# A change to a kernel

A Trainium2 kernel in raw Bass. Each change is traced through the code before it is run; then its result is given, and at the end why.

## The inputs

From the reference program:

~~~python
kernel_name = 'mk_rec_standalone_d1_rec_r8_06926e'
_drawn_inputs = setup_inputs
def setup_inputs(seed: int=0):
    np.random.seed(seed)
    _w = jnp.asarray
    def _rec_inputs():
        import jax
        import jax.numpy as jnp
        _rk = jax.random.key(seed)
        r_inputs = -0.000292821 + 1.00034 * jax.random.normal(jax.random.fold_in(_rk, 1), (1024, 32, 64), jnp.float32)
        return r_inputs
    r_inputs = _rec_inputs()
    def _L0_rec_setup():
        import jax, jax.numpy as jnp
        import numpy as np
        B, F_SIZE, DIM = (256, 32, 64)
        LAYER_SIZES = (128, 128)
        def _cin_forward(inputs, Ws, bs):
            batch, _, dim = inputs.shape
            x0 = inputs
            h = inputs
            finals = []
            n_layers = len(Ws)
            for i in range(n_layers):
                H = h.shape[1]
                M = x0.shape[1]
                z = jnp.einsum('bhd,bmd->bhmd', h, x0).reshape(batch, H * M, dim)
                out = jnp.einsum('bcd,oc->bod', z, Ws[i]) + bs[i][None, :, None]
                out = jax.nn.relu(out)
                size = Ws[i].shape[0]
                if i != n_layers - 1:
                    h = out[:, :size // 2, :]
                    finals.append(out[:, size // 2:, :])
                else:
                    finals.append(out)
            result = jnp.concatenate(finals, axis=1)
            return jnp.sum(result, axis=-1)
        key = jax.random.key(seed)
        k1, k2, k3 = jax.random.split(key, 3)
        inputs = jax.random.normal(k1, (B, F_SIZE, DIM), dtype=jnp.float32)
        W0 = jax.random.normal(k2, (128, F_SIZE * F_SIZE), dtype=jnp.float32) * 0.03
        b0 = jnp.zeros((128,), dtype=jnp.float32)
        W1 = jax.random.normal(k3, (128, 64 * F_SIZE), dtype=jnp.float32) * 0.03
        b1 = jnp.zeros((128,), dtype=jnp.float32)
        return {'inputs': inputs, 'W0': W0, 'b0': b0, 'W1': W1, 'b1': b1}
    _L0_rec_all = _L0_rec_setup()
    _L0_rec_in = {k: v for k, v in _L0_rec_all.items() if k in ('W0', 'b0', 'W1', 'b1')}
    del _L0_rec_all
    return {'r_inputs': r_inputs, 'L0_rec_W0': _L0_rec_in['W0'], 'L0_rec_b0': _L0_rec_in['b0'], 'L0_rec_W1': _L0_rec_in['W1'], 'L0_rec_b1': _L0_rec_in['b1']}
def setup_inputs(seed=0):
    import zlib
    import numpy as np
    out = dict(_drawn_inputs(seed))
    spreads = {'L0_rec_b0': (0.0, 0.1), 'L0_rec_b1': (0.0, 0.1)}
    factors = {}
    for name, (base, spread) in spreads.items():
        noise = np.random.default_rng([zlib.crc32(name.encode()), seed]).standard_normal(out[name].shape)
        drawn = base * np.exp(spread * noise) if base else spread * noise
        out[name] = jnp.asarray(drawn.astype(out[name].dtype))
    for name, factor in factors.items():
        out[name] = (out[name] * factor).astype(out[name].dtype)
    return out
~~~

## The kernel

This version passes the check below.

~~~python
from contextlib import ExitStack
import concourse.bass as bass
from concourse import mybir
F32 = mybir.dt.float32
F32R = mybir.dt.float32r
ALU = mybir.AluOpType
ACT = mybir.ActivationFunctionType
AX_X = mybir.AxisListType.X
P = 128
N = 512
H = 64
DIM = 64
BPC = N // DIM
BODY = 4
LEAD = 3
RING = 4
GPC = 5
SPLIT1 = 3
SPLIT0 = 1
assert LEAD < BODY and (BODY * GPC) % RING == 0
PAIRS = 40
COPY1, COPY2, COPY3 = [(0, 0, 40)], [(40, 0, 24), (104, 24, 16)], [(64, 0, 40)]
def past(count, n):
    return not isinstance(count, int) or count >= n
def build(nc, fields, spread, w0, w0swap, w1, takes, b0, b1, outT):
    S = fields.shape[1]
    CHUNKS = S // N
    BATCH = S // DIM
    assert CHUNKS % BODY == 0
    with ExitStack() as ctx:
        def sb(name, shape, dt=F32):
            return ctx.enter_context(nc.sbuf_tensor(name, shape, dt))
        def ps(name, shape):
            return ctx.enter_context(nc.psum_tensor(name, shape, F32))
        def sem(name):
            return ctx.enter_context(nc.semaphore(name))
        qv = sb("qv", [P, BODY, 5, N])
        au = sb("au", [P, 2, 2, N])
        z = sb("z", [P, RING, 4, N])
        zh = sb("zh", [P, RING, SPLIT1, N], F32R)
        zl = sb("zl", [P, RING, SPLIT1, N], F32R)
        pair_h = sb("pair_h", [P, 2, N], F32R)
        pair_l = sb("pair_l", [P, N], F32R)
        h = sb("h", [H, 2, N])
        p_sb = sb("p_sb", [P, 2, 4, N])
        r1 = sb("r1", [P, N])
        staged_w1 = p_sb[:, 1].rearrange("p i n -> p (i n)").rearrange("p (s o) -> p s o", o=P)
        staged = z[:, RING - 1].rearrange("p s n -> p (s n)").rearrange("p (s o) -> p s o", o=P)
        staged_w0, staged_w0swap = staged[:, 0:5], staged[:, 5:10]
        w0f = sb("w0f", [P, 5, P])
        w0h = sb("w0h", [P, 5, P], F32R)
        w0l = sb("w0l", [P, 5, P], F32R)
        wuv_low = sb("wuv_low", [P, P])
        wuv = sb("wuv", [P, P], F32R)
        w1f = sb("w1f", [P, 4, P])
        w1h = sb("w1h", [P, 16, P], F32R)
        w1l = sb("w1l", [P, 16, P], F32R)
        takes_sb = sb("takes_sb", [P, 2])
        b0_sb = sb("b0_sb", [P, 1])
        b1_sb = sb("b1_sb", [P, 1])
        sum0 = sb("sum0", [P, BATCH + BODY * BPC])
        sum1 = sb("sum1", [P, BATCH])
        p_ps = ps("p_ps", [P, 4, N])
        au_ps = ps("au_ps", [P, 2, N])
        out0 = ps("out0", [P, N])
        out1 = ps("out1", [P, N])
        w0_loaded = sem("w0_loaded")
        w1_loaded = sem("w1_loaded")
        qv_loaded = [sem(f"qv_loaded{s}") for s in range(BODY)]
        au_loaded = [sem(f"au_loaded{s}") for s in range(BODY)]
        w0f_ready = sem("w0f_ready")
        w0h_ready = sem("w0h_ready")
        w0l_ready = sem("w0l_ready")
        w1h_ready = sem("w1h_ready")
        w1l_ready = sem("w1l_ready")
        au_ready = sem("au_ready")
        z_ready = sem("z_ready")
        zh_ready = sem("zh_ready")
        zl1_ready = sem("zl1_ready")
        zl0_ready = sem("zl0_ready")
        pair_ready = sem("pair_ready")
        pair_h_ready = sem("pair_h_ready")
        pair_l_ready = sem("pair_l_ready")
        group_done = sem("group_done")
        layer0_done = sem("layer0_done")
        h_ready = sem("h_ready")
        p_spread = [sem(f"p_spread{s}") for s in range(2)]
        p_ready = sem("p_ready")
        r1_ready = sem("r1_ready")
        sum0_ready = sem("sum0_ready")
        sum1_ready = sem("sum1_ready")
        stored = sem("stored")
        block = ctx.enter_context(nc.Block())
        def is_last(c, n=1):
            return isinstance(c, int) and c >= CHUNKS - n
        def leads(c):
            return LEAD + (min(c, CHUNKS - LEAD) if isinstance(c, int) else c)
        def group1(c, j):
            return 4 * c + leads(c) + j
        def slot1(c, k, j):
            return (group1(c, j) if isinstance(c, int) else k * GPC + LEAD + j) % RING
        def group0(c):
            return c if isinstance(c, int) and c < LEAD else c * GPC + 4 - 4 * LEAD
        def slot0(c, k):
            return (group0(c) if isinstance(c, int) else k * GPC + 4 - 4 * LEAD) % RING
        def run(eng, chunk):
            for k in range(BODY):
                chunk(k, k)
            with eng.Fori(BODY, CHUNKS - BODY, BODY) as base:
                for k in range(BODY):
                    chunk(base + k, k)
            for k in range(BODY):
                chunk(CHUNKS - BODY + k, k)
        def next_(k, n=1):
            return (k + n) % BODY
        @block.sync
        def _(sp):
            def load_au(c, k):
                if past(c, 2):
                    sp.wait_ge(au_ready, c - 1)
                sp.dma_start(au[:, k % 2], spread[0:2, :, bass.ds(c * N, N)].rearrange("a p n -> p a n")).then_inc(au_loaded[k], 16)
            def load_qv(c, k):
                if past(c, BODY):
                    sp.wait_ge(z_ready, (c - BODY) * GPC + LEAD + 4)
                sp.dma_start(qv[:, k, 0:4], bass.AP(fields.tensor, c * N, [[0, 16], [4 * S, 8], [S, 4], [1, N]])).then_inc(qv_loaded[k], 16)
                sp.dma_start(qv[:, k, 4], spread[2, :, bass.ds(c * N, N)]).then_inc(qv_loaded[k], 16)
            def spread_h(c, k):
                sp.wait_ge(h_ready, c + 1)
                for i in range(4):
                    sp.dma_start(p_sb[:, k % 2, i], h[i:H:4, k % 2].unsqueeze(1).to_broadcast([H // 4, 8, N])).then_inc(p_spread[k % 2], 16)
            def chunk(c, k):
                if not past(c, LEAD):
                    load_qv(c, k)
                if not is_last(c):
                    load_au(c + 1, next_(k))
                if isinstance(c, int) and c == 3:
                    sp.wait_ge(w1l_ready, 1)
                if past(c, 2):
                    spread_h(c - 2, next_(k, -2))
                if past(c, LEAD):
                    load_qv(c, k)
            sp.dma_start(staged_w0, w0).then_inc(w0_loaded, 16)
            sp.dma_start(staged_w0swap, w0swap).then_inc(w0_loaded, 16)
            load_au(0, 0)
            run(sp, chunk)
            spread_h(CHUNKS - 2, BODY - 2)
            spread_h(CHUNKS - 1, BODY - 1)
            sp.wait_ge(sum0_ready, CHUNKS)
            sp.wait_ge(sum1_ready, CHUNKS)
            sp.dma_start(outT[0:64, :], sum0[H:P, 0:BATCH]).then_inc(stored, 16)
            sp.dma_start(outT[64:192, :], sum1[:, :]).then_inc(stored, 16)
            sp.wait_ge(stored, 32)
        @block.scalar
        def _(act):
            act.dma_start(takes_sb[:], takes).then_inc(w0_loaded, 16)
            act.dma_start(b0_sb[:], b0).then_inc(w0_loaded, 16)
            def fetch(c, k):
                act.wait_ge(au_loaded[k], 16 * (c // BODY + 1))
                if past(c, 1):
                    act.wait_ge(pair_l_ready, 2 * c)
                nc.scalar.activation(au_ps[:], au[:, k % 2], ACT.Copy).then_inc(au_ready, 1)
            def high(group, slot, split):
                act.wait_ge(z_ready, group + 1)
                nc.scalar.activation(zh[:, slot, 0:split], z[:, slot, 0:split], ACT.Copy).then_inc(zh_ready, 1)
            def high1(c, k, i):
                high(group1(c, i), slot1(c, k, i), SPLIT1)
            def high0(c, k):
                high(group0(c), slot0(c, k), SPLIT0)
            def high_pair(c):
                act.wait_ge(pair_ready, c + 1)
                if past(c, 1):
                    act.wait_ge(layer0_done, c)
                nc.scalar.activation(pair_h[:], au_ps[:], ACT.Copy).then_inc(pair_h_ready, 1)
            def relu_h(c, k):
                act.wait_ge(layer0_done, c + 1)
                nc.scalar.activation(h[:, k % 2], out0[0:H], ACT.Relu, bias=b0_sb[0:H]).then_inc(h_ready, 1)
            def fetch_p(c, k, half):
                if half == 0:
                    act.wait_ge(p_spread[k % 2], 4 * 16 * (c // 2 + 1))
                if past(c, 1):
                    act.wait_ge(z_ready, group1(c - 1, 2 * half + 1) + 1)
                some = slice(2 * half, 2 * half + 2)
                nc.scalar.activation(p_ps[:, some], p_sb[:, k % 2, some], ACT.Copy).then_inc(p_ready, 1)
            def sums0(c):
                for b in range(BPC):
                    row = out0[H:P, b * DIM:(b + 1) * DIM]
                    last = nc.scalar.activation(row, row, ACT.Relu, bias=b0_sb[H:P],
                                                accum_out=sum0[H:P, bass.ds(c * BPC + b, 1)])
                last.then_inc(sum0_ready, 1)
            def relu1(c):
                act.wait_ge(group_done, group1(c, 3) + 1)
                if past(c, 1):
                    act.wait_ge(sum1_ready, c)
                nc.scalar.activation(r1[:], out1[:], ACT.Relu, bias=b1_sb[:]).then_inc(r1_ready, 1)
            fetch(0, 0)
            act.wait_ge(w0f_ready, 1)
            nc.scalar.activation(w0h[:], w0f[:], ACT.Copy).then_inc(w0h_ready, 1)
            high0(0, 0)
            high_pair(0)
            fetch(1, 1)
            high0(1, 1)
            relu_h(0, 0)
            high_pair(1)
            sums0(0)
            fetch(2, 2)
            high0(2, 2)
            act.wait_ge(w1_loaded, 3 * 16)
            nc.scalar.activation(w1h[:], staged_w1, ACT.Copy).then_inc(w1h_ready, 1)
            relu_h(1, 1)
            sums0(1)
            high_pair(2)
            fetch_p(0, 0, 0)
            fetch_p(0, 0, 1)
            def chunk(c, k):
                high1(c, k, 0)
                if not is_last(c, LEAD):
                    fetch(c + LEAD, next_(k, LEAD))
                if past(c, 1):
                    relu1(c - 1)
                high1(c, k, 1)
                if not is_last(c, 2):
                    relu_h(c + 2, next_(k, 2))
                if not is_last(c):
                    fetch_p(c + 1, next_(k), 0)
                high1(c, k, 2)
                high1(c, k, 3)
                if not is_last(c, 2):
                    sums0(c + 2)
                if not is_last(c, LEAD):
                    high0(c + LEAD, next_(k, LEAD))
                    high_pair(c + LEAD)
                if not is_last(c):
                    fetch_p(c + 1, next_(k), 1)
            run(act, chunk)
            relu1(CHUNKS - 1)
        @block.gpsimd
        def _(pool):
            pool.wait_ge(qv_loaded[0], 2 * 16)
            for dst, src in ((staged_w1, w1), (b1_sb[:], b1), (w1f[:], w1.rearrange("p (i j) o -> p i j o", i=4)[:, :, 3])):
                pool.dma_start(dst, src).then_inc(w1_loaded, 16)
            def chunk(c, k):
                for i in range(4):
                    slot = slot1(c, k, i)
                    pool.wait_ge(zh_ready, group1(c, i) + 1)
                    nc.gpsimd.tensor_tensor(zl[:, slot], z[:, slot, 0:SPLIT1], zh[:, slot].bitcast(F32), ALU.subtract).then_inc(zl1_ready, 1)
            run(pool, chunk)
        @block.vector
        def _(dve):
            def products0(c, k):
                slot = slot0(c, k)
                dve.wait_ge(qv_loaded[k], 2 * 16 * (c // BODY + 1))
                dve.wait_ge(au_ready, c + 1)
                if past(c, LEAD):
                    dve.wait_ge(group_done, group0(c) - RING + 1)
                nc.vector.tensor_tensor(z[:, slot, 0:3], au_ps[:, 0].unsqueeze(1).to_broadcast([P, 3, N]), qv[:, k, 0:3], ALU.mult).then_inc(z_ready, 1)
            def products_pair(c, k):
                dve.wait_ge(z_ready, group0(c) + 1)
                nc.vector.tensor_tensor(au_ps[:], au_ps[:], qv[:, k, 3:5], ALU.mult).then_inc(pair_ready, 1)
            def products1(c, k, i):
                slot = slot1(c, k, i)
                if i % 2 == 0:
                    dve.wait_ge(p_ready, 2 * c + i // 2 + 1)
                if past(group1(c, i), RING):
                    dve.wait_ge(group_done, group1(c, i) - RING + 1)
                nc.vector.tensor_tensor(z[:, slot], p_ps[:, i].unsqueeze(1).to_broadcast([P, 4, N]), qv[:, k, 0:4], ALU.mult).then_inc(z_ready, 1)
            def low0(c, k):
                slot = slot0(c, k)
                dve.wait_ge(zh_ready, group0(c) + 1)
                nc.vector.tensor_tensor(zl[:, slot, 0:SPLIT0], z[:, slot, 0:SPLIT0], zh[:, slot, 0:SPLIT0].bitcast(F32), ALU.subtract).then_inc(zl0_ready, 1)
            def low_pair(c):
                dve.wait_ge(pair_h_ready, c + 1)
                nc.vector.tensor_tensor(pair_h[64:64 + PAIRS, 1], au_ps[64:64 + PAIRS, 1], pair_h[64:64 + PAIRS, 1].bitcast(F32), ALU.subtract).then_inc(pair_l_ready, 1)
                nc.vector.tensor_tensor(pair_l[:], au_ps[:, 0], pair_h[:, 0].bitcast(F32), ALU.subtract).then_inc(pair_l_ready, 1)
            def sums1(c):
                dve.wait_ge(r1_ready, c + 1)
                nc.vector.tensor_reduce(sum1[:, bass.ds(c * BPC, BPC)], r1[:].rearrange("p (b d) -> p b d", d=DIM), AX_X, ALU.add).then_inc(sum1_ready, 1)
            dve.wait_ge(w0_loaded, 4 * 16)
            nc.vector.tensor_tensor(w0f[:], staged_w0, staged_w0swap, ALU.add).then_inc(w0f_ready, 1)
            dve.wait_ge(w0h_ready, 1)
            nc.vector.tensor_tensor(w0l[:], w0f[:], w0h[:].bitcast(F32), ALU.subtract).then_inc(w0l_ready, 1)
            dve.wait_ge(w0l_ready, 1)
            nc.vector.tensor_scalar(wuv_low[:], w0l[:, 4].bitcast(F32), takes_sb[:, 1:2], None, ALU.mult).then_inc(w0l_ready, 1)
            dve.wait_ge(w0l_ready, 2)
            nc.vector.scalar_tensor_tensor(wuv[:], w0h[:, 4].bitcast(F32), takes_sb[:, 0:1], wuv_low[:], ALU.mult, ALU.add).then_inc(w0l_ready, 1)
            products0(0, 0)
            products_pair(0, 0)
            low0(0, 0)
            low_pair(0)
            products0(1, 1)
            products_pair(1, 1)
            low0(1, 1)
            low_pair(1)
            products0(2, 2)
            products_pair(2, 2)
            dve.wait_ge(w1h_ready, 1)
            nc.vector.tensor_tensor(w1l[:], staged_w1, w1h[:].bitcast(F32), ALU.subtract).then_inc(w1l_ready, 1)
            low0(2, 2)
            low_pair(2)
            def chunk(c, k):
                products1(c, k, 0)
                if past(c, 1) and not is_last(c, 2):
                    low0(c + 2, next_(k, 2))
                    low_pair(c + 2)
                products1(c, k, 1)
                products1(c, k, 2)
                products1(c, k, 3)
                if past(c, 1):
                    sums1(c - 1)
                if not is_last(c, LEAD):
                    products0(c + LEAD, next_(k, LEAD))
                    products_pair(c + LEAD, next_(k, LEAD))
            run(dve, chunk)
            sums1(CHUNKS - 1)
        @block.tensor
        def _(pe):
            def contract1(c, k, i):
                slot = slot1(c, k, i)
                if i == 0 and past(c, 1):
                    pe.wait_ge(r1_ready, c)
                pe.wait_ge(zh_ready, group1(c, i) + 1)
                for j in range(SPLIT1):
                    nc.tensor.matmul(out1[:], w1h[:, 4 * i + j], zh[:, slot, j], start=i == 0 and j == 0, stop=False)
                    nc.tensor.matmul(out1[:], w1l[:, 4 * i + j], zh[:, slot, j], start=False, stop=False)
                nc.tensor.matmul(out1[:], w1f[:, i], z[:, slot, 3], start=False, stop=False)
                pe.wait_ge(zl1_ready, 4 * c + i + 1)
                for j in range(SPLIT1):
                    last = nc.tensor.matmul(out1[:], w1h[:, 4 * i + j], zl[:, slot, j], start=False, stop=i == 3 and j == SPLIT1 - 1)
                last.then_inc(group_done, 1)
            def contract0(c, k):
                slot = slot0(c, k)
                if past(c, 1):
                    pe.wait_ge(h_ready, c)
                    pe.wait_ge(sum0_ready, c)
                pe.wait_ge(zh_ready, group0(c) + 1)
                for j in range(SPLIT0):
                    nc.tensor.matmul(out0[:], w0h[:, j], zh[:, slot, j], start=j == 0, stop=False)
                    nc.tensor.matmul(out0[:], w0l[:, j], zh[:, slot, j], start=False, stop=False)
                for j in range(SPLIT0, 3):
                    nc.tensor.matmul(out0[:], w0f[:, j], z[:, slot, j], start=False, stop=False)
                pe.wait_ge(pair_h_ready, c + 1)
                nc.tensor.matmul(out0[:], w0h[:, 3], pair_h[:, 0], start=False, stop=False)
                nc.tensor.matmul(out0[:], w0l[:, 3], pair_h[:, 0], start=False, stop=False)
                pe.wait_ge(zl0_ready, c + 1)
                for j in range(SPLIT0):
                    last = nc.tensor.matmul(out0[:], w0h[:, j], zl[:, slot, j], start=False, stop=False)
                last.then_inc(group_done, 1)
                pe.wait_ge(pair_l_ready, 2 * (c + 1))
                nc.tensor.matmul(out0[:], w0h[:, 3], pair_l[:], start=False, stop=False)
                nc.tensor.matmul(out0[:], wuv[:], pair_h[:, 1], start=False, stop=True).then_inc(layer0_done, 1)
            pe.wait_ge(w0h_ready, 1)
            pe.wait_ge(w0l_ready, 3)
            for c in range(LEAD):
                contract0(c, c)
            pe.wait_ge(w1_loaded, 3 * 16)
            pe.wait_ge(w1h_ready, 1)
            pe.wait_ge(w1l_ready, 1)
            def chunk(c, k):
                for i in range(4):
                    contract1(c, k, i)
                if not is_last(c, LEAD):
                    contract0(c + LEAD, next_(k, LEAD))
            run(pe, chunk)
def kernel(r_inputs, L0_rec_W0, L0_rec_b0, L0_rec_W1, L0_rec_b1):
    import numpy as np
    import concourse.bacc as bacc
    from concourse.bass_utils import run_bass_kernel_spmd
    x = np.asarray(r_inputs)
    B, M, D = x.shape
    fields = np.ascontiguousarray(np.transpose(x, (1, 0, 2))).reshape(M, B * D)
    pairs = np.array([(4 * k + i, 4 * k + j) for k in range(4) for i in range(4) for j in range(i, 4)])
    s, i, mb = (t.reshape(-1) for t in np.meshgrid(np.arange(4), np.arange(4), np.arange(8), indexing="ij"))
    block = np.where(s < 3, (mb + s + 1) % 8, 4 + mb % 4)
    fa = (4 * block + i)[:, None]
    fq = 4 * mb[:, None] + np.arange(4)[None, :]
    w0t = np.concatenate([np.asarray(L0_rec_W0).T, np.zeros((1, 128), np.float32)], axis=0)
    uv = np.zeros((P, 2), int)
    rows = np.full((P, 5), 1024)
    swapped = np.full((P, 5), 1024)
    rows[:, 0:4] = fa * 32 + fq
    swapped[:, 0:4] = np.where(block[:, None] != mb[:, None], fq * 32 + fa, 1024)
    takes = np.zeros((P, 2), np.float32)
    for part, copy in ((0, COPY1), (1, COPY2), (0, COPY3)):
        for first, pair, n in copy:
            u, v = pairs[pair:pair + n, 0], pairs[pair:pair + n, 1]
            uv[first:first + n] = pairs[pair:pair + n]
            rows[first:first + n, 4] = u * 32 + v
            swapped[first:first + n, 4] = np.where(u != v, v * 32 + u, 1024)
            takes[first:first + n, part] = 1
    w1 = np.asarray(L0_rec_W1).reshape(128, 16, 4, 8, 4).transpose(1, 3, 2, 4, 0).reshape(128, 16, 128)
    spread = fields[np.stack([fa[:, 0], uv[:, 0], uv[:, 1]])]
    arrays = {"fields": fields, "spread": spread, "w0": w0t[rows], "w0swap": w0t[swapped], "w1": w1, "takes": takes,
              "b0": np.asarray(L0_rec_b0).reshape(128, 1), "b1": np.asarray(L0_rec_b1).reshape(128, 1)}
    arrays = {name: np.ascontiguousarray(a) for name, a in arrays.items()}
    nc = bacc.Bacc("TRN2", target_bir_lowering=False, num_devices=1)
    args = [nc.dram_tensor(name, a.shape, mybir.dt.from_np(a.dtype), kind="ExternalInput").ap() for name, a in arrays.items()]
    outT = nc.dram_tensor("outT", (192, B), F32, kind="ExternalOutput").ap()
    build(nc, *args, outT)
    res = run_bass_kernel_spmd(nc, [arrays], core_ids=[0])
    return np.ascontiguousarray(res.results[0]["outT"].T)
~~~

## The check

Each version is built for the chip and then run in the instruction-level simulator with its race detector on. The run must end, and the outputs must be finite and agree with the reference within bounds. A version can fail by a data race, a semaphore race, a deadlock, NaN or inf, wrong values, a read of memory that it has not written, or a refusal by the build. The simulator fills memory that was never written with NaN and refuses most reads of bytes that still belong to an earlier tile.

## Change 1, to the kernel above

~~~diff
--- before.py
+++ after.py
@@ -218,10 +218,10 @@
                 if past(c, 1):
                     relu1(c - 1)
                 high1(c, k, 1)
+                if not is_last(c):
+                    fetch_p(c + 1, next_(k), 0)
                 if not is_last(c, 2):
                     relu_h(c + 2, next_(k, 2))
-                if not is_last(c):
-                    fetch_p(c + 1, next_(k), 0)
                 high1(c, k, 2)
                 high1(c, k, 3)
                 if not is_last(c, 2):
@@ -300,12 +300,13 @@
                 products1(c, k, 0)
                 if past(c, 1) and not is_last(c, 2):
                     low0(c + 2, next_(k, 2))
+                if past(c, 1):
+                    sums1(c - 1)
+                if past(c, 1) and not is_last(c, 2):
                     low_pair(c + 2)
                 products1(c, k, 1)
                 products1(c, k, 2)
                 products1(c, k, 3)
-                if past(c, 1):
-                    sums1(c - 1)
                 if not is_last(c, LEAD):
                     products0(c + LEAD, next_(k, LEAD))
                     products_pair(c + LEAD, next_(k, LEAD))
~~~

### Trace

1. Hunks in order.
 - ACT `chunk`: `fetch_p(c + 1, next_(k), 0)` moves ahead of `relu_h(c + 2, ...)`. Touched: `p_sb` slot (c+1)%2, `p_ps[:, 0:2]`, `h[:, c%2]`, `out0`, and semaphores `p_spread`, `z_ready`, `p_ready`, `layer0_done`, `h_ready`.
 - DVE `chunk`: `sums1(c - 1)` moves from after `products1(c, k, 3)` to between `low0(c + 2)` and `low_pair(c + 2)`. Touched: `r1`, `sum1`, `pair_h`, `pair_l`, `au_ps`, and semaphores `r1_ready`, `sum1_ready`, `pair_h_ready`, `pair_l_ready`. Shapes and indices stay the same.

2. Sizes: S = 1024*64 = 65536, so CHUNKS = 65536/512 = 128. Chunks 0 to 3 are peeled with integer c, chunks 4 to 123 run in the loop, and chunks 124 to 127 are peeled again.

3. Hunk 1: can the earlier `fetch_p(c+1, half 0)` wait for something behind it on ACT? It waits on `p_spread[(c+1)%2]`, which needs `spread_h(c+1)`, which needs `h_ready` >= c+2. That increment is `relu_h(c+1)`, issued in ACT chunk c-1, or in the prologue for c = 0. On SP, the work ahead of `spread_h(c+1)` (SP chunk c+3) includes `load_au(c+4)`, waiting `au_ready` >= c+3. That is `fetch(c+2)`, in ACT chunk c-1. `load_qv(c+2)` waits `z_ready` >= 5c-3, met by the last group of chunk c-2. No backward dependence on `relu_h(c+2)`.

4. Hunk 1, memory: `p_ps[:, 0:2]` for c+1 overwrites what `products1(c, 0)` and `products1(c, 1)` read. The line `act.wait_ge(z_ready, group1(c - 1, 2 * half + 1) + 1)` covers both reads. `relu_h(c+2)` overwrites the h slot read by `spread_h(c)`; the full `p_spread` count awaited by `fetch_p(c, 0)` one chunk earlier closes that. PE's `contract0(c+3)` waits `h_ready` c+3, merely delivered a little later. Hunk 1 holds.

5. Hunk 2: what does `sums1(c-1)` now wait for in its new place? `dve.wait_ge(r1_ready, c + 1)` with argument c-1 asks for `r1_ready` >= c. The c-th increment is `relu1(c - 1)`, placed in ACT chunk c after `high1(c, k, 0)` and after `fetch(c + LEAD, ...)`.

6. What does that `fetch(c+3)` wait for? It has `act.wait_ge(pair_l_ready, 2 * c)`, so for argument c+3 the threshold is 2c+6. Each `low_pair` adds 2, so the threshold requires `low_pair(0)` through `low_pair(c+2)`. In DVE program order, `low_pair(c+2)` for c >= 1 is in chunk c, now behind `sums1(c-1)`.

7. First trip, c = 0. The DVE prologue ran `low_pair(0)`, `low_pair(1)` and `low_pair(2)`: `pair_l_ready` = 6. ACT `fetch(3)` needs 6 and passes. On DVE `past(0, 1)` is false, so neither `sums1` nor `low_pair` occurs. Chunk 0 is untouched by the new order, and `products_pair(3)` follows at its end.

8. Second trip, c = 1. DVE issues `products1(1, 0)`, then `low0(3)`, then `sums1(0)`, which stops at `r1_ready` >= 1. ACT issues `high1(1, 0)`, then `fetch(4)`, which stops at `pair_l_ready` >= 8. The count is 6; the missing two come only from `low_pair(3)`, behind `sums1(0)` on DVE. The missing `r1_ready` comes only from `relu1(0)`, behind `fetch(4)` on ACT.

9. Is there another route to either increment? `r1_ready` is incremented only in `relu1`; in chunk 0 `past(c, 1)` is false, so `relu1(0)` was not issued earlier. `pair_l_ready` is incremented only in `low_pair`. Both waits stand in their engine's own instruction stream, and the Trainium skill (PSUM page) calls the ScalarE and VectorE queues strict FIFO, so later work cannot slip past. The cycle is closed.

10. Did the old order avoid it? There `low_pair(3)` preceded `products1(1, 1)` and `sums1(0)`, depending only on `pair_h_ready` >= 4, from `high_pair(3)` at the end of ACT chunk 0. `fetch(4)` was released before anything needed `relu1(0)`. The cycle is therefore new.

11. Other effects: moving `sums1` changes no addresses, and `relu1` still waits `sum1_ready`. No data race or wrong value is met before chunk 1. Operand forms are unchanged, so no build refusal follows from the printed lines. The forecast is a certain stop in chunk 1: ACT in `fetch(4)` and DVE in `sums1(0)` wait on each other, on every schedule.

Verdict before the run: it deadlocks (chance of passing: 2 in 100).

### Result

The version deadlocked.

~~~text
DeadlockException: Deadlock detected!
simulate(): machine quiescent with 27 timeline(s) still parked — deadlock:
  core 0 I-1026: parked on SemWait { wait: SyncWait { sync_type: semaphore, id: 117, ant_name: Some("zh_ready"), wait_mode: sem_ge_imm, wait_value: Some(10), wait_reg: None }, receive_overhead_ns: 35 }
  core 0 I-1241: parked on SemWait { wait: SyncWait { sync_type: semaphore, id: 129, ant_name: Some("r1_ready"), wait_mode: sem_ge_imm, wait_value: Some(1), wait_reg: None }, receive_overhead_ns: 7 }
[cut]
~~~

## Trying a fix

Step 8 found this. `r1_ready` >= 1 is awaited by `sums1(0)` and by PE in `contract1(1, ...)`; the message does not say which is I-1241. `zh_ready` >= 10 is Pool's wait for `high1(1, 1)`. The repair tried here issues `low_pair(c + 2)` before `sums1(c - 1)`, which still precedes `products1(c, k, 1)`.

~~~diff
--- before.py
+++ after.py
@@ -301,8 +301,8 @@
                 if past(c, 1) and not is_last(c, 2):
                     low0(c + 2, next_(k, 2))
-                if past(c, 1):
-                    sums1(c - 1)
                 if past(c, 1) and not is_last(c, 2):
                     low_pair(c + 2)
+                if past(c, 1):
+                    sums1(c - 1)
                 products1(c, k, 1)
                 products1(c, k, 2)
~~~

With `low_pair(c + 2)` first, `fetch(c + LEAD)` gets its 2c+6 and `relu1(c - 1)` can issue. `relu1` otherwise needs only PE's finished chunk c-1 and `sums1(c - 2)`, both earlier. The new risk is `products1(c, k, 1)` behind `sums1`, but `high1(c, k, 1)` and `fetch_p(c + 1)` follow `relu1` on ACT, so no cycle closes. Counts and addresses are unchanged, and the last chunks skip both `fetch` and `low_pair`. Chance of passing: 95 in 100.

The patched version passed the check.

The run confirms that `low_pair(c + 2)` before `sums1(c - 1)` cures the fault; the patched version was not run on a chip. It gives up only `sums1` ahead of `low_pair`. Moving `relu1(c - 1)` ahead of `fetch` on ACT would also break the cycle.

"awaited by `sums1(0)` and by PE" is false: PE stops earlier, in `contract0(3)`, so I-1241 is DVE. "PE's finished chunk c-1" overstates: `relu1` needs `contract1(c-1, 3)`.

## Why change 1 failed

The rule comes from the code: a cycle closes when, on each of two engines, the wait precedes the increment that the other needs. Before the change, DVE issued `low_pair(c + 2)` ahead of `sums1(c - 1)`, so ACT's `fetch` was released first.

A chip would hang too: the Trainium skill's hang guide names unsatisfiable waits as a cause, and strict FIFO queues offer no way past. Not run on a chip.

The trace in hindsight. The verdict of a deadlock was right. Steps 5 to 9 decided it: the thresholds recount correctly, and each of the two semaphores has a single source, as step 9 says.

The printed `r1_ready` value agrees with step 8. The printed lines do not show ACT's wait on `pair_l_ready`, so that half of the cycle rests on the code and on the patch that passed. The patched version keeps the earlier `fetch_p` on ACT and passes, which supports steps 3 and 4, though no run tested that hunk alone. No second fault appeared.

To carry over. When a wait is moved earlier on one engine, list the increments now left behind it, and check with real counts whether the engine that must satisfy the wait first needs one of them, directly or through another engine, starting with the first trip where the guards let both calls run.
